# A change to a kernel

A Trainium2 kernel in raw Bass. Each change is traced through the code before it is run; then its result is given, and at the end why.

## The inputs

From the reference program:

~~~python
kernel_name = 'mk_adj_resnorm_d4_adj_64_8d98d6'
~~~

The reference program's inputs, by name, type and shape:

~~~text
x: float32 [16, 1024, 64]
adj: int32 [16, 1024, 1024]
L0_gnn_W: float32 [64, 64]
L0_gnn_a: float32 [128]
L1_gnn_W: float32 [64, 64]
L1_gnn_a: float32 [128, 1]
L1_gnn_bias: float32 [1, 64]
L2_gnn_Wq: float32 [64, 512]
L2_gnn_bq: float32 [512]
L2_gnn_Wk: float32 [64, 512]
L2_gnn_bk: float32 [512]
L2_gnn_Wv: float32 [64, 512]
L2_gnn_bv: float32 [512]
L2_gnn_edge_bias: float32 [5, 8]
L2_gnn_Wp: float32 [512, 64]
L2_gnn_bp: float32 [64]
L3_gnn_lin_w: float32 [64, 64]
L3_gnn_lin_b: float32 [64]
L3_gnn_W_w: float32 [64, 128]
L3_gnn_a: float32 [64, 1]
~~~

## The kernel

This version passes the check below. Parts that the changes do not touch are left out, as marked.

~~~python
from contextlib import ExitStack
import concourse.bass as bass
from concourse import mybir
F32 = mybir.dt.float32
F32R = mybir.dt.float32r
BF16 = mybir.dt.bfloat16
I32 = mybir.dt.int32
ALU = mybir.AluOpType
ACT = mybir.ActivationFunctionType
AX = mybir.AxisListType
P = 128
B, N, F = 16, 1024, 64
NT = N // P
H, HP = 8, 4
TYPES = 5
HALF = N // 2
MASKED = -9.0e15
CODE = 2.0 ** -100
ALPHA = (0.2, 0.1, 0.2)
GAIN = tuple((1.0 - a) / a for a in ALPHA)
EPS = 1e-5
TILES2 = H * NT
STEPS2 = HP * NT
QUADS = STEPS2 // 2
MOVED = QUADS - 1
LAG = 5
# ... lines 27 to 32 stand in the diff
def extra_use(s):
    pair, t = divmod(s, NT)
    if t == 6 and pair:
        return ("heads", pair - 1)
    if pair + 1 < HP:
        return {3: ("q", 2 * pair + 2), 4: ("q", 2 * pair + 3), 5: ("vw", pair + 1)}.get(t)
    return None
def in_quad(n):
    s, h = divmod(n, 2)
    k, half = divmod(s, 2)
    return k, half, h, k < MOVED
def moved_before(k):
    return len(range(k % 4, k, 4))
MOVES = tuple(len(range(r, MOVED, 4)) for r in range(4))
def ahead_uses():
    uses = []
    for layer in range(2):
        uses += [("column", 1), ("values", 1)] if layer else []
        uses += [("a", layer * NT + t) for t in range(NT)]
        uses += [("outA", layer), ("xTa", layer)]
    return uses + [("q", 0), ("q", 1), ("vw", 0)]
def layer2_uses(tail):
    uses = [("tile3", 0)] if tail else []
    for s in range(STEPS2):
        if extra_use(s):
            uses.append(extra_use(s))
        if tail and s == 1:
            uses.append(("out3", 0))
        uses += [("tile", n) for n in (2 * s, 2 * s + 1) if not in_quad(n)[3]]
    return uses + [("heads", HP - 1)]
def numbered(uses):
    return {name: n for n, name in enumerate(uses)}
FIRST = numbered(ahead_uses() + layer2_uses(False))
BODY = numbered([("xT2", 0), ("v3", 0)] + ahead_uses() + layer2_uses(True))
# ... lines 67 to 72 left out
def side_work(u, ahead):
    act = dve = pe = 0.0
    T, kk = divmod(u, 16)
    act += {2: 1.0}.get(u, 0.0) + (1.3 if T and kk == 4 else 0.0) + (0.6 if T == NT // 2 + 1 and kk == 2 else 0.0)
    dve += {3: 1.2}.get(u, 0.0) + (1.6 if T and kk == 3 else 0.0) + (1.2 if T and kk == 6 else 0.0)
    pe += {0: 0.4, 3: 0.4}.get(kk, 0.0) + (1.0 if T and kk == 14 else 0.0)
# ... lines 79 to 81 left out
    if layer < 2:
        tiles = v < 4 * NT
        act += (1.1 if v % 4 == 2 and tiles else 0.0) + (1.3 if v % 4 == 0 and 4 <= v <= 4 * NT else 0.0)
        act += {28: 0.6, 43: 0.6, 47: 0.6, 55: 1.0 + 2.0 * layer}.get(v, 0.0)
        dve += (1.2 if v % 4 == 1 and 5 <= v <= 4 * NT + 1 else 0.0) + (1.3 if v % 4 == 3 and tiles else 0.0)
        dve += {46: 3.4, 48: 4.0, 51: 0.8 + 0.8 * layer}.get(v, 0.0)
        pe += (0.9 if v % 4 == 0 and tiles else 0.0) + {17: 1.8, 25: 1.8, 33: 1.8, 41: 1.8, 44: 1.0, 53: 1.0}.get(v, 0.0)
    act += {58: 1.0, 62: 0.8, SPAN + 59: 1.0, SPAN + 63: 1.0}.get(u, 0.0)
    dve += {59: 1.2, SPAN + 56: 1.2, SPAN + 60: 1.2, SPAN + 64: 1.2}.get(u, 0.0)
    dve += 1.2 if u % 10 == 3 and u < 80 else 0.0
    pe += {56: 1.8, 60: 1.8, SPAN + 57: 1.1, SPAN + 58: 1.8, SPAN + 61: 1.1, SPAN + 64: 1.1}.get(u, 0.0)
# ... lines 93 to 109 left out
def build(nc, x, xT, adj, W0, W0T, a0T, W1, W1T, a1T, bias1, WqT, bq, WkT, bk, WvT, bv, edge_bias, Wp, bp,
          lin_w, lin_wT, lin_b, W_wT, a3, out):
    with ExitStack() as ctx:
        def sb(name, shape, dt=F32):
            return ctx.enter_context(nc.sbuf_tensor(name, shape, dt))
        def sem(name):
            return ctx.enter_context(nc.semaphore(name))
        psum = ctx.enter_context(nc.psum_tensor("psum", [P, 8, HALF], F32))
        def banks(first):
            return psum[:, first:first + 2, :].rearrange("p a b -> p (a b)")
# ... lines 120 to 200 left out
        def quad_of(first):
            return work[:, first:first + 4, :].rearrange("p a b -> p (a b)")
        blocks = [quad_of(8), quad_of(12)]
        quadT = [quad_of(4), quad_of(16), spare[:]]
# ... lines 205 to 218 left out
        s_setup = sem("s_setup")
        s_vec = sem("s_vec")
        s_typed = sem("s_typed")
        s_pool = sem("s_pool")
        s_xin = sem("s_xin")
        s_xin_free = sem("s_xin_free")
        s_adj = [sem(f"s_adj{i}") for i in range(2)]
        s_adj_free = sem("s_adj_free")
        s_mask_next = sem("s_mask_next")
        s_first_mask = sem("s_first_mask")
        s_mask = sem("s_mask")
        s_top = sem("s_top")
        s_top_all = sem("s_top_all")
        s_flag = sem("s_flag")
        s_turned = sem("s_turned")
        s_turn_free = sem("s_turn_free")
        s_hi_a = sem("s_hi_a")
        s_relu_a = sem("s_relu_a")
        s_probs_a = sem("s_probs_a")
        s_blocks_a = sem("s_blocks_a")
        s_moved_a = sem("s_moved_a")
        s_pv_a = sem("s_pv_a")
        s_copied_a = sem("s_copied_a")
        s_min_a = sem("s_min_a")
        s_elu_a = sem("s_elu_a")
        s_var_a = sem("s_var_a")
        s_rstd_a = sem("s_rstd_a")
        s_xn_a = sem("s_xn_a")
        s_xTa = sem("s_xTa")
        s_column0 = sem("s_column0")
        s_column0_read = sem("s_column0_read")
        s_values0 = sem("s_values0")
        s_values0_read = sem("s_values0_read")
        s_beta = sem("s_beta")
        s_beta4 = sem("s_beta4")
        s_scores = sem("s_scores")
        s_relu = sem("s_relu")
        s_leaky = sem("s_leaky")
# ... lines 257 to 262 stand in the diff
        s_acc = sem("s_acc")
        s_accA = sem("s_accA")
        s_var2 = sem("s_var2")
        s_rstd2 = sem("s_rstd2")
        s_xn2 = sem("s_xn2")
        s_side = sem("s_side")
        s_side_act = sem("s_side_act")
        s_side_dve = sem("s_side_dve")
        s_ucol_dve = sem("s_ucol_dve")
        s_ring_act = sem("s_ring_act")
        s_ring_dve = sem("s_ring_dve")
        s_ring_free = sem("s_ring_free")
        s_top3 = sem("s_top3")
        s_probs3 = sem("s_probs3")
        s_blocks3 = sem("s_blocks3")
        s_moved3 = sem("s_moved3")
        s_pv3 = sem("s_pv3")
        s_copied3 = sem("s_copied3")
        s_min3 = sem("s_min3")
        s_elu3 = sem("s_elu3")
        s_var3 = sem("s_var3")
        s_rstd3 = sem("s_rstd3")
        s_xn3 = sem("s_xn3")
        s_store = sem("s_store")
        SETUP = 19
        FROM_ONE = (s_turn_free, s_turned, s_ring_free, s_store)
        ONE = 1
        first = (FIRST, 0)
        def body(g):
            return (BODY, len(FIRST) + g * len(BODY))
        last = (LAST, len(FIRST) + (B - 1) * len(BODY))
        def fill(eng, it, name):
            eng.wait_ge(s_turn_free, ONE + it[1] + it[0][name])
        def filled(eng, it, name):
            eng.wait_ge(s_turned, ONE + it[1] + it[0][name] + 1)
        def in_sbuf(eng, it, name):
            eng.wait_ge(s_turn_free, ONE + it[1] + it[0][name] + 1)
        block = ctx.enter_context(nc.Block())
        loads = []
        @block.sync
        def _(sp):
            def load(dst, src):
                loads.append(1)
                with nc.allow_non_contiguous_dma(reason="small constants"):
                    sp.dma_start(dst, src).then_inc(s_load, 16)
            def ready(sem_, value):
                if not isinstance(value, int):
                    value = sp.to_reg(value)
                    sp.wait_ge(s_setup, SETUP)
                sp.wait_ge(sem_, value)
            def load_x(g):
                sp.dma_start(x_in[:], x[bass.ds(g, 1)].rearrange("a (t p) f -> p (a t) f", p=P)).then_inc(s_xin, 16)
                sp.dma_start(xT_in, xT[bass.ds(g, 1)].rearrange("a f n -> f (a n)")).then_inc(s_xin, 16)
            def load_adj(g, t):
                sp.dma_start(adj_in[:, t % 2, :],
                             adj[bass.ds(g, 1), t * P:(t + 1) * P, :].rearrange("a p j -> p (a j)")).then_inc(s_adj[t % 2], 16)
            def next_adj(g, t):
# ... lines 320 to 328 stand in the diff
            def move_quads(g, more, tail):
                ready(s_moved_a, (g * NT + NT) * MOVE_DONE)
                if more:
                    ready(s_xin_free, g + 1)
                    load_x(g + 1)
                    next_adj(g + 1, 0)
                    next_adj(g + 1, 1)
                for k in range(MOVED):
                    ready(s_blocks, g * 4 * MOVED + 4 * k + 4)
                    if k >= 3:
                        ready(s_pv, g * QUADS + k - 2)
                    if k == 0 and tail is not None:
                        ready(s_pv3, tail * NT + NT)
# ... lines 342 to 348 stand in the diff
            def move_pair(g, m):
                ready(s_blocks_a, g * 2 * NT + 2 * m + 2)
                if m or not_first(g):
                    ready(s_pv_a, g * NT + m)
                move(pairA_T.rearrange("p (a y) -> p a y", a=4), blocksA[m % 2], s_moved_a)
            def move_tile(g, T):
                ready(s_blocks3, g * (NT - 1) + T + 1)
                if T:
                    ready(s_pv3, g * NT + T)
                move(tile3T.rearrange("p (a y) -> p a y", a=4), blocks3, s_moved3)
            def copy_mask():
                sp.dma_start(mask[:], mask_next[:]).then_inc(s_mask, 16)
            def layer3(g):
                move_pair(g + 1, 0)
                move_pair(g + 1, 1)
                move_tile(g, 0)
                move_pair(g + 1, 2)
                move_pair(g + 1, 3)
                move_tile(g, 1)
                move_tile(g, 2)
                move_tile(g, 3)
                move_pair(g + 1, 4)
                move_pair(g + 1, 5)
                move_tile(g, 4)
                move_pair(g + 1, 6)
                move_pair(g + 1, 7)
                move_tile(g, 5)
                move_tile(g, 6)
                ready(s_ring_free, ONE + g * GROUPS + GROUPS - 15)
                copy_mask()
            def store(g):
                ready(s_xn3, g * 2 + 2)
                sp.dma_start(out[bass.ds(g, 1)].rearrange("a (t p) f -> p (a t) f", p=P), yout[:]).then_inc(s_store, 16)
            load(WS[:, 0, 0:F], W0)
# ... lines 383 to 415 left out
            with sp.Fori(0, B - 2) as g:
                layer3(g)
                move_quads(g + 1, True, g)
            layer3(B - 2)
            move_quads(B - 1, False, B - 2)
            for T in range(NT - 1):
                move_tile(B - 1, T)
            store(B - 1)
            sp.wait_ge(s_store, ONE + 16 * B)
        LOADED = 16 * len(loads)
        @block.tensor
        def _(pe):
# ... lines 428 to 443 left out
            pe.wait_ge(s_setup, SETUP)
            pe.wait_ge(s_const, 6)
            def both_ready(free, sem_, value):
                if not isinstance(value, int):
                    free, value = pe.to_reg(free), pe.to_reg(value)
                    pe.wait_ge(s_setup, SETUP)
                pe.wait_ge(s_turn_free, free)
                pe.wait_ge(sem_, value)
            def turn_rows(src, width=P):
                for t in range(NT):
                    mm = pe.transpose(turn[0:width, t * P:(t + 1) * P], src(t), ident[:])
                return mm
            def from_xT(dst, weights, src=xTa):
                for c in range(2):
                    mm = pe.matmul(dst[:, c * HALF:(c + 1) * HALF], weights, src[:, c * HALF:(c + 1) * HALF],
# ... lines 459 to 466 left out
            def make_values(dst, src, w):
                for j in range(NT):
                    mm = pe.matmul(dst[:, j * P:j * P + w.shape[1]], src[:, j * P:(j + 1) * P], w, start=True, stop=True)
# ... lines 470 to 510 left out
            def pv_pair(g, m):
# ... lines 512 to 518 left out
                pe.wait_ge(s_moved_a, (g * NT + m + 1) * MOVE_DONE)
                src = pairA_T.rearrange("p (a b t i) -> p b a t i", a=4, t=2, i=32)
                cols = slice(HALF + p % 2 * 2 * P, HALF + p % 2 * 2 * P + 2 * P)
                for j in range(NT):
                    half = slice(F * (j % 2), F * (j % 2) + F)
                    dst = outT[half, cols].rearrange("p (t a i) -> p a t i", t=2, a=4)
                    mm = pe.matmul(dst, values[layer][:, j, :], src[:, j, :, :, :], start=(j < 2), stop=(j >= NT - 2))
# ... lines 526 to 566 left out
            def slot_free(g, n, tail):
                if n >= 2:
                    pe.wait_ge(s_leaky, g * TILES2 + n - 1)
                elif tail is not None:
                    pe.wait_ge(s_probs3, tail * NT + NT - 1 + n)
            def scores(g, it, n, tail):
                slot = score[n % 2]
                s, h = divmod(n, 2)
                pair, t = divmod(s, NT)
                rows_ = slice(t * P, (t + 1) * P)
                if n == 0:
                    pe.wait_ge(s_mask, g * 16 + 16)
                if t == 0:
                    in_sbuf(pe, it, ("q", 2 * pair + h))
                slot_free(g, n, tail)
                for c in range(2):
                    cols = slice(c * HALF, (c + 1) * HALF)
                    pe.matmul(slot[:, cols], ident_b[:], mask[:, t, cols], start=True, stop=False)
                for k, left in enumerate((q_hi[:, pair % 2, h, rows_], q_lo[:, pair % 2, h, rows_])):
                    for c in range(2):
                        cols = slice(c * HALF, (c + 1) * HALF)
                        mm = pe.matmul(slot[:, cols], left, x_split[:, cols], start=False, stop=(k == 1))
                mm.then_inc(s_scores, 1)
            def turn_tile(g, it, n):
                fill(pe, it, ("tile", n))
                pe.wait_ge(s_probs, g * TILES2 + n + 1)
                turned(turn_rows(lambda t: probs[n % 4][:, t * P:(t + 1) * P]))
            def pv_quad(g, it, k, part_, tail):
                pair, tt = divmod(k, 4)
                if part_ == 0:
                    if tt == 0:
                        in_sbuf(pe, it, ("vw", pair))
                    if tt % 2 == 0 and pair:
                        pe.wait_ge(s_copied, g * 2 * HP + 2 * pair - (tt == 0))
                    if k == 0 and tail is not None:
# ... lines 602 to 608 stand in the diff
                    for h in range(2):
                        dst = outT[F * h:F * h + F, cols].rearrange("p (t a i) -> p a t i", t=2, a=4)
                        mm = pe.matmul(dst, vw[:, pair % 2, j, F * h:F * h + F],
                                       src[:, j, :, h, :].rearrange("p a (t i) -> p a t i", t=2),
                                       start=(j == 0), stop=(j == NT - 1))
                if part_ == 1:
                    mm.then_inc(s_pv, 1)
            def pv_last(it, half):
                in_sbuf(pe, it, ("tile", TILES2 - 3 + 2 * half))
                src = last_rows[half].rearrange("p (b a h i) -> p b a h i", a=4, h=2, i=32)
                cols = slice((NT - 2 + half) * P, (NT - 1 + half) * P)
                for j in range(NT):
                    for h in range(2):
                        mm = pe.matmul(outT[F * h:F * h + F, cols], vw[:, (HP - 1) % 2, j, F * h:F * h + F],
                                       src[:, j, :, h, :], start=(j == 0), stop=(j == NT - 1))
                if half == 1:
                    mm.then_inc(s_pv, 1)
            def turn_heads(g, it, pair):
                fill(pe, it, ("heads", pair))
                pe.wait_ge(s_copied, g * 2 * HP + 2 * pair + 2)
                turned(turn_rows(lambda t: heads_T[:, t * P:(t + 1) * P]))
            def layer2(g, it, tail):
                scores(g, it, 0, tail)
                if tail is not None:
                    turn_tile3(tail, it)
                scores(g, it, 1, tail)
                for s in range(STEPS2 - 1):
                    n = 2 * s
                    extra = extra_use(s)
                    scores(g, it, n + 2, tail)
                    if extra:
                        if extra[0] == "heads":
                            turn_heads(g, it, extra[1])
                        elif extra[0] == "q":
                            make_q(g, it, extra[1])
                        else:
                            make_vw(g, it, extra[1])
                    if tail is not None and s == 0:
                        in_sbuf(pe, it, ("tile3", 0))
                        pv_tile(tail, NT - 1)
                    if tail is not None and s == 1:
                        turn_out3(tail, it)
                    if s >= LAG:
                        pv_quad(g, it, (s - LAG) // 2, (s - LAG) % 2, tail)
                    if not in_quad(n)[3]:
                        turn_tile(g, it, n)
                    scores(g, it, n + 3, tail)
                    if not in_quad(n)[3]:
                        turn_tile(g, it, n + 1)
                pv_quad(g, it, MOVED - 2, 0, tail)
                turn_tile(g, it, TILES2 - 2)
                pv_quad(g, it, MOVED - 2, 1, tail)
                turn_tile(g, it, TILES2 - 1)
                pv_last(it, 0)
                pv_quad(g, it, MOVED - 1, 0, tail)
                pv_quad(g, it, MOVED - 1, 1, tail)
                pv_last(it, 1)
                turn_heads(g, it, HP - 1)
# ... lines 667 to 670 left out
            def pv_tile(g, T):
# ... lines 672 to 675 left out
                src = tile3T.rearrange("p (a b i) -> p b a i", a=4, i=32)
                for j in range(NT):
                    half = slice(F * (j % 2), F * (j % 2) + F)
                    dst = outT[half, T % 4 * P:(T % 4 + 1) * P].rearrange("p (a i) -> p a i", a=4)
                    mm = pe.matmul(dst, values[3][:, j, :], src[:, j, :, :], start=(j < 2), stop=(j >= NT - 2))
                mm.then_inc(s_pv3, 1)
# ... lines 682 to 685 left out
            def layer3(g, it, more):
                pe.wait_ge(s_leaky, g * TILES2 + TILES2)
                if more:
# ... lines 689 to 696 left out
                if more:
                    pe.wait_ge(s_values0_read, g + 2)
                from_xT(score[0], G_of(0)).then_inc(s_side, 1)
                if more:
# ... lines 701 to 704 left out
                for u in range(GROUPS):
# ... lines 706 to 733 left out
                    if T and kk == 14:
                        pe.wait_ge(s_moved3, (g * (NT - 1) + T) * MOVE_DONE)
                        pv_tile(g, T - 1)
                    if more:
                        ahead(g + 1, it, u)
            first_products(0)
            for u in range(GROUPS):
                ahead(0, first, u)
            layer2(0, first, None)
            with pe.Fori(0, B - 1) as g:
                layer3(g, body(g), True)
                layer2(g + 1, body(g), g)
            layer3(B - 1, last, False)
            turn_tile3(B - 1, last)
            in_sbuf(pe, last, ("tile3", 0))
            pv_tile(B - 1, NT - 1)
            turn_out3(B - 1, last)
        @block.scalar
        def _(act):
# ... lines 753 to 760 left out
            def values_copy(g, it, layer):
# ... lines 762 to 765 left out
                parts = (turn if layer else score[0]).rearrange("p (j c) -> p j c", c=P)
                act.activation(values[layer], parts[:, :, 0:F], ACT.Copy)
                act.activation(sbias[:].unsqueeze(2), parts[:, :, F:F + 1], ACT.Copy, scale=GAIN[layer])\
# ... lines 769 to 798 left out
            def q_high(it, h, count):
                filled(act, it, ("q", h))
                act.activation(q_hi[:, h // 2 % 2, h % 2, :], turn, ACT.Identity, bias=q_bias[:, h:h + 1])\
                   .then_inc(count, 1)
# ... lines 803 to 833 left out
            def relu(g, n):
# ... lines 835 to 838 left out
                if n >= 4:
                    act.wait_ge(s_blocks, g * 4 * MOVED + n - 3)
# ... lines 841 to 849 left out
            def copy_out(g, pair, c):
                if pair and c == 0:
                    act.wait_ge(s_acc, g * HP + pair + 1)
                act.wait_ge(s_pv, g * QUADS + 4 * pair + 2 * c + 2)
                cols = slice(c * HALF, (c + 1) * HALF)
                act.activation(heads_T[:, cols], outT[:, cols], ACT.Copy).then_inc(s_copied, 1)
            def layer2(g, it, tail):
                vw_copy(it, 0)
                if tail is not None:
                    exp3(tail, NT - 1)
                relu(g, 0)
                relu(g, 1)
                for s in range(STEPS2):
                    pair, t = divmod(s, NT)
                    n = 2 * s
                    more = s + 1 < STEPS2
                    extra = extra_use(s)
                    exps(g, n)
                    if more:
                        relu(g, n + 2)
                    if extra and extra[0] == "q":
                        q_high(it, extra[1], s_hi)
                    if extra and extra[0] == "vw":
                        vw_copy(it, extra[1])
                    exps(g, n + 1)
                    if more:
                        relu(g, n + 3)
                    if tail is not None and s == 0:
                        copy_out3(tail, 1)
                    if tail is not None and s == 4:
                        elu3(tail)
                    if t == 1 and pair:
                        copy_out(g, pair - 1, 0)
                    if t == 5 and pair:
                        copy_out(g, pair - 1, 1)
                copy_out(g, HP - 1, 0)
                copy_out(g, HP - 1, 1)
# ... lines 887 to 892 left out
            def copy_out3(g, c):
                if c == 0:
                    act.wait_ge(s_store, ONE + g * 16)
                act.wait_ge(s_pv3, g * NT + 4 * c + 4)
# ... lines 897 to 900 left out
            def layer3(g, it, more):
                if more:
# ... lines 903 to 909 left out
                src = score[0].rearrange("p (a b) -> p a b", b=32)
                act.activation(ucol[0:F, :, :], src[0:F, :, 0:16], ACT.Copy, scale=mag[0:F, 0:1]).then_inc(s_side_act, 1)
# ... lines 912 to 916 left out
                for u in range(GROUPS):
# ... lines 918 to 922 left out
                    for q in act_units(u, more):
# ... lines 924 to 929 left out
                    if more:
                        ahead(g + 1, it, u)
            column_high(0, first, 0)
            values_copy(0, first, 0)
            for u in range(GROUPS):
                ahead(0, first, u)
            layer2(0, first, None)
            with act.Fori(0, B - 1) as g:
                layer3(g, body(g), True)
                layer2(g + 1, body(g), g)
            layer3(B - 1, last, False)
            exp3(B - 1, NT - 1)
            copy_out3(B - 1, 1)
            elu3(B - 1)
        @block.vector
        def _(dve):
# ... lines 946 to 950 left out
            def ready(sem_, value):
                if not isinstance(value, int):
                    value = dve.to_reg(value)
                    dve.wait_ge(s_setup, SETUP)
                dve.wait_ge(sem_, value)
            setup_count = [0]
            def done(ins):
                setup_count[0] += 1
                ins.then_inc(s_setup, 1)
# ... lines 960 to 965 left out
            for l in range(2):
                done(dve.tensor_copy(WS[:, l, F:F + 1], psum[0:F, 0, 2 * l:2 * l + 1]))
                done(dve.tensor_copy(WD[:, l, :], psum[0:F, 0, 2 * l + 1:2 * l + 2].to_broadcast([F, P])))
            aq = psum[:, 1, :].rearrange("p (h f) -> p h f", h=H)
            for k in range(2):
                done(dve.tensor_scalar(Aq[:, :, k, :], aq, F ** -0.5, None, ALU.mult))
            done(dve.tensor_copy(Cv[:].rearrange("p a b -> p (a b)"), psum[:, 2, :]))
            link(dve.tensor_scalar(q_bias[:], psum[:, 5, 0:H], F ** -0.5, None, ALU.mult))
            done(dve.tensor_tensor(bp_b[:], bp_b[:], psum[:, 6, 0:F], ALU.add))
            link(dve.tensor_scalar(cbeta[:], psum[0:F + 1, 3, 0:H], GAIN[2] * F ** -0.5, None, ALU.mult))
            done(dve.scalar_tensor_tensor(out=cbeta[F:F + 1, :], in0=eb[F:F + 1, 1, :], scalar=GAIN[2],
                                          in1=cbeta[F:F + 1, :], op0=ALU.mult, op1=ALU.add))
            for s in range(2):
                for k in range(2):
                    done(dve.tensor_copy(G[:, s, k, :], psum[0:F + 1, 4, s * F:(s + 1) * F]))
            link(dve.tensor_tensor(delta[:], eb[:], eb[:, 1:2, :].to_broadcast([P, TYPES, H]), ALU.subtract))
            done(dve.tensor_scalar(delta[:], delta[:], GAIN[2], None, ALU.mult))
# ... lines 983 to 985 left out
            done(dve.scalar_tensor_tensor(out=mag[:], in0=a3_s[:], scalar=1.0 - ALPHA[2], in1=sgn[:], op0=ALU.mult,
                                          op1=ALU.mult))
            done(dve.tensor_copy(pick[0:F, 15:16], sgn[0:F, :]))
            done(dve.tensor_copy(pick[F:P, 31:32], sgn[F:P, :]))
            done(dve.tensor_scalar(lin3[0:F, :], sgn[0:F, 0:1].to_broadcast([F, P]),
                                   ALPHA[2] / (1.0 - ALPHA[2]), None, ALU.mult))
            done(dve.memset(neg_half[:], -0.5))
            assert setup_count[0] == SETUP, setup_count
            SETUP_STEPS = chain[0]
            dve.wait_ge(s_setup, SETUP)
# ... lines 996 to 1020 left out
            def blocks_a(g, m):
                if m % 2 == 0 and (m >= 4 or not_first(g)):
                    dve.wait_ge(s_moved_a, (g * NT + m // 2 - 1) * MOVE_DONE)
                dve.wait_ge(s_probs_a, g * 2 * NT + m + 1)
                dst = blocksA[m // 2 % 2].rearrange("p (c b t i) -> p c b t i", c=4, t=2, i=32)
                dve.transpose(dst[:, :, :, m % 2, :], by_part(probsA))\
                   .then_inc(s_blocks_a, 1)
            def single_out(it, name, y, low, sums, bias, res, done):
                single_read(it, name, y, sums)
                in_sbuf(dve, it, name)
                single_elu(y, low, bias, res, done)
# ... lines 1032 to 1036 left out
            def single_elu(y, low, bias, res, done):
                link(dve.tensor_tensor(y, y, rinv[:, 0:NT].unsqueeze(2).to_broadcast([P, NT, F]), ALU.mult))
                if bias is not None:
                    link(dve.tensor_tensor(y, y, bias[:].unsqueeze(1).to_broadcast([P, NT, F]), ALU.add))
                dve.tensor_scalar(low, y, 0.0, None, ALU.min).then_inc(done, 1)
# ... lines 1042 to 1059 left out
            def scaled_to(places, centred, done):
                for half in (slice(0, NT // 2), slice(NT // 2, NT)):
                    for dst in places:
                        ins = dve.tensor_tensor(dst[:, half, :], centred[:, half, :],
                                                rstd[:, half].unsqueeze(2).to_broadcast([P, NT // 2, F]), ALU.mult)
                    ins.then_inc(done, 1)
# ... lines 1066 to 1097 left out
                    dve.wait_ge(s_hi_a, g * HIS_A + 3)
                    dve.tensor_tensor(x_split[F:P, :], turn[F:P, :], x_split[F:P, :].bitcast(F32), ALU.subtract)\
                       .then_inc(s_turn_free, 1)
                if u == SPAN + 60:
                    q_low(it, 0, g)
                if u == SPAN + 64:
                    q_low(it, 1, g)
                if u % 10 == 3 and u < 80:
                    if u == 3:
                        dve.wait_ge(s_mask_next, g + 1)
                    top_of(u // 10)
                if u == 81:
                    dve.tensor_reduce(top_code[:, 0:1], top_codes[:], AX.X, ALU.max).then_inc(s_top, 1)
            def leaky(g, n, flagged):
                if not flagged:
                    ready(s_relu, g * TILES2 + n + 1)
                    dve.tensor_tensor_reduce(probs[n % 4], score[n % 2], probs[n % 4], -ALPHA[2], 3.0e38, ALU.add,
                                             ALU.min, least[:, n % 4:n % 4 + 1]).then_inc(s_leaky, 1)
                    return
                s, h = divmod(n, 2)
                pair, t = divmod(s, NT)
                head = 2 * pair + h
                scaled = probs[n % 4]
                ready(s_relu, g * TILES2 + n + 1)
                typed(dve.tensor_scalar(scaled, score[n % 2], GAIN[2], beta4[:, t, head:head + 1], ALU.mult, ALU.add))
                for k in range(2, TYPES):
                    for cols in (slice(0, HALF), slice(HALF, N)):
                        typed(dve.tensor_scalar(part, mask[:, t, cols], k * CODE, delta[:, k, head:head + 1],
                                                ALU.is_equal, ALU.mult))
                        typed(dve.tensor_tensor(scaled[:, cols], scaled[:, cols], part, ALU.add))
                typed(dve.scalar_tensor_tensor(out=scaled, in0=scaled, scalar=ALPHA[2], in1=scaled, op0=ALU.mult,
                                               op1=ALU.max))
                dve.tensor_tensor_reduce(scaled, scaled, scaled, -0.5 / GAIN[2], 3.0e38, ALU.add, ALU.min,
                                         least[:, n % 4:n % 4 + 1]).then_inc(s_leaky, 1)
# ... lines 1132 to 1139 stand in the diff
                    dve.transpose(dst[:, :, :, h, half, :], by_part(probs[n % 4]))\
                       .then_inc(s_blocks, 1)
                    return
                if h == 0 and half == 0:
                    dve.wait_ge(s_mask_next, g + 2)
                if h == 0 and half == 1:
                    dve.wait_ge(s_pv, g * QUADS + MOVED - 2)
                filled(dve, it, ("tile", n))
                dst = last_rows[half].rearrange("p (b a h i) -> p b a h i", a=4, h=2, i=32)
                dve.tensor_copy(dst[:, :, :, h, :], turn.rearrange("p (b a i) -> p b a i", a=4, i=32))\
                   .then_inc(s_turn_free, 1)
            def pair_times(by):
                dve.tensor_tensor(z2.rearrange("p t h f -> p (t h) f"),
                                  turn.rearrange("p (t f) -> p t f", f=F),
                                  by[:].unsqueeze(2).to_broadcast([P, 2 * NT, F]), ALU.mult).then_inc(s_turn_free, 1)
            def pair_out(g, it, pair):
                link(dve.reciprocal(rinv[:], rowsum[:, pair % 2, :]))
                if pair:
                    dve.wait_ge(s_acc, g * HP + pair + 1)
                filled(dve, it, ("heads", pair))
                pair_times(rinv)
            def layer2(g, it, flagged, tail):
                if tail is not None:
                    top_tile3(tail, NT - 1)
                leaky(g, 0, flagged)
                if tail is not None:
                    copy_tile3(it)
                leaky(g, 1, flagged)
                for s in range(STEPS2):
                    n = 2 * s
                    more = s + 1 < STEPS2
                    extra = extra_use(s)
                    if extra and extra[0] == "heads":
                        pair_out(g, it, extra[1])
                    if more:
                        leaky(g, n + 2, flagged)
                    if extra and extra[0] == "q":
                        q_low(it, extra[1], g)
                    turn_tile(g, it, n)
                    if more:
                        leaky(g, n + 3, flagged)
                    turn_tile(g, it, n + 1)
                    if tail is not None:
                        if s == 2:
                            out3_read(it)
                        if s == 3:
                            out3_elu(it)
                        if s == 5:
                            norm3_stats(tail)
                        if s == 6:
                            norm3_rest()
                        if s == 8:
                            final3(tail)
            def either_layer2(g, it, tail):
# ... lines 1194 to 1196 left out
                with dve.If(top_type > 1):
                    typed_base[:] = [g * TYPED, 0]
                    layer2(g, it, True, tail)
                    assert typed_base[1] == TYPED, typed_base
                with dve.Else():
                    chain[0] = links
                    layer2(g, it, False, tail)
# ... lines 1204 to 1208 left out
            def blocks_tile3(g, T):
                if T:
                    dve.wait_ge(s_moved3, (g * (NT - 1) + T) * MOVE_DONE)
# ... lines 1212 to 1227 left out
            def norm3_rest():
                norm_rest(yout[:], zb3, s_var3)
            def final3(g):
                dve.wait_ge(s_rstd3, g + 1)
                scaled_to((yout[:],), zb3, s_xn3)
            def layer3(g, it, more):
                link(dve.reciprocal(rinv[:], rowsum[:, (HP - 1) % 2, :]))
                dve.wait_ge(s_acc, g * HP + HP)
# ... lines 1236 to 1243 left out
                if more:
# ... lines 1245 to 1250 left out
                for u in range(GROUPS):
# ... lines 1252 to 1257 left out
                    for q in [q for q in range(4) if q not in act_units(u, more)]:
# ... lines 1259 to 1264 left out
                    if more:
                        ahead(g + 1, it, u)
            LINKS_A, LINKS_2, LINKS_2N, LINKS_3, LINKS_T = 15, HP - 1, 6, NT, 7
# ... lines 1268 to 1270 left out
            column_low(first, 0, 0)
            for u in range(GROUPS):
                ahead(0, first, u)
            either_layer2(0, first, None)
            assert chain[0] == LINKS_A + LINKS_2, chain
            with dve.Fori(0, B - 1) as g:
                chain[:] = [0, g * BODY_LINKS + FIRST_LINKS]
                layer3(g, body(g), True)
                either_layer2(g + 1, body(g), g)
                assert chain[0] == BODY_LINKS, chain
            chain[:] = [0, (B - 1) * BODY_LINKS + FIRST_LINKS]
            layer3(B - 1, last, False)
            top_tile3(B - 1, NT - 1)
# ... lines 1284 to 1286 left out
            norm3_stats(B - 1)
            norm3_rest()
            final3(B - 1)
        @block.gpsimd
        def _(pool):
# ... lines 1292 to 1306 left out
            pool.wait_ge(s_setup, SETUP)
            def convert(k, base, t):
                arrived = pool.to_reg((k * (NT // 2) + t // 2 + 1) * 16)
                before = pool.to_reg(base + 2 * t) if t else None
                pool.wait_ge(s_setup, SETUP)
                pool.wait_ge(s_adj[t % 2], arrived)
                if t:
                    pool.wait_ge(s_pool, before)
                pool.tensor_scalar(mask_next[:, t, :], adj_in[:, t % 2, :], float(TYPES - 1), CODE, ALU.min, ALU.mult)\
                    .then_inc(s_pool, 1)
                pool.tensor_scalar(no_edge[:], adj_in[:, t % 2, :], 0.0, MASKED, ALU.is_le, ALU.mult)\
                    .then_inc(s_adj_free, 1)
                pool.wait_ge(s_adj_free, k * NT + t + 1)
                pool.tensor_tensor(mask_next[:, t, :], mask_next[:, t, :], no_edge[:], ALU.add).then_inc(
                    s_mask_next if t == NT - 1 else s_pool, 1)
            def largest(g):
                at = pool.to_reg(g + 1)
                pool.wait_ge(s_setup, SETUP)
                pool.wait_ge(s_top, at)
                pool.partition_all_reduce(top_code[:, 1:2], top_code[:, 0:1], P, bass.bass_isa.ReduceOp.max)\
                    .then_inc(s_top_all, 1)
                pool.wait_ge(s_setup, SETUP)
                pool.wait_ge(s_top_all, at)
                pool.tensor_scalar(flag[:], top_code[:, 1:2], 0.0, 1.0 / CODE, ALU.max, ALU.mult)\
                    .then_inc(s_flag, 1)
            def inverse_deviation(var, done, count):
                pool.wait_ge(var, count)
                pool.tensor_tensor(rstd[:], rstd[:], neg_half[:], ALU.pow).then_inc(done, 1)
            CONV = 2 * NT - 1
            def add_pair(g, it, pair):
                for k in range(2):
                    if k == 0:
                        in_sbuf(pool, it, ("heads", pair))
                        pool.wait_ge(s_acc, g * HP + pair + 1)
                    else:
                        pool.wait_ge(s_accA, g * (HP - 1) + pair + 1)
                    pool.tensor_tensor(acc[:], acc[:], z2[:, :, k, :], ALU.add).then_inc(
                        s_accA if k == 0 else s_acc, 1)
            def ahead(g):
# ... lines 1346 to 1377 stand in the diff
        'edge_bias', 'Wp', 'bp', 'lin_w', 'lin_wT', 'lin_b', 'W_wT', 'a3']
def kernel(x, adj, L0_gnn_W, L0_gnn_a, L1_gnn_W, L1_gnn_a, L1_gnn_bias, L2_gnn_Wq, L2_gnn_bq, L2_gnn_Wk, L2_gnn_bk,
           L2_gnn_Wv, L2_gnn_bv, L2_gnn_edge_bias, L2_gnn_Wp, L2_gnn_bp, L3_gnn_lin_w, L3_gnn_lin_b, L3_gnn_W_w,
           L3_gnn_a):
    import numpy as np
    import concourse.bacc as bacc
    from concourse.bass_utils import run_bass_kernel_spmd
    def t(a):
        return np.ascontiguousarray(np.asarray(a).T)
    x = np.asarray(x)
    data = dict(
        x=x, xT=np.ascontiguousarray(x.transpose(0, 2, 1)), adj=adj,
        W0=L0_gnn_W, W0T=t(L0_gnn_W), a0T=t(np.asarray(L0_gnn_a).reshape(2, F)),
        W1=L1_gnn_W, W1T=t(L1_gnn_W), a1T=t(np.asarray(L1_gnn_a).reshape(2, F)), bias1=L1_gnn_bias,
        WqT=t(L2_gnn_Wq), bq=L2_gnn_bq, WkT=t(L2_gnn_Wk), bk=L2_gnn_bk, WvT=t(L2_gnn_Wv), bv=L2_gnn_bv,
        edge_bias=L2_gnn_edge_bias, Wp=L2_gnn_Wp, bp=L2_gnn_bp,
        lin_w=L3_gnn_lin_w, lin_wT=t(L3_gnn_lin_w), lin_b=L3_gnn_lin_b, W_wT=t(L3_gnn_W_w), a3=L3_gnn_a)
    nc = bacc.Bacc("TRN2", target_bir_lowering=False, num_devices=1, dynamic_dma_scratch_size=1024)
    arrays, args = {}, []
    for name in _INS:
        a = np.ascontiguousarray(data[name])
        arrays[f"in_{name}"] = a
        args.append(nc.dram_tensor(f"in_{name}", a.shape, mybir.dt.from_np(a.dtype), kind="ExternalInput").ap())
    args.append(nc.dram_tensor("out", (B, N, F), F32, kind="ExternalOutput").ap())
    build(nc, *args)
    r = run_bass_kernel_spmd(nc, [arrays], core_ids=[0])
    return r.results[0]["out"]
~~~

## The check

Each version is built for the chip and then run in the instruction-level simulator with its race detector on. The run must end, and the outputs must be finite and agree with the reference within bounds. A version can fail by a data race, a semaphore race, a deadlock, NaN or inf, wrong values, a read of memory that it has not written, or a refusal by the build. The simulator fills memory that was never written with NaN and refuses most reads of bytes that still belong to an earlier tile.

## Change 1, to the kernel above

~~~diff
--- before.py
+++ after.py
@@ -27,6 +27,8 @@
 GROUPS = NT * 16
 KEEP = 16
 MOVE_DONE = 16 * 16
+SP_DONE = 12 * 16
+REST_DONE = 4 * 16
 SPAN = 63
 HIS_A = 5
 HIS = H - 2 + 1
@@ -257,6 +259,7 @@
         s_probs = sem("s_probs")
         s_blocks = sem("s_blocks")
         s_moved = [sem(f"s_quad_moved{i}") for i in range(4)]
+        s_moved_rest = [sem(f"s_quad_moved_rest{i}") for i in range(4)]
         s_pv = sem("s_pv")
         s_copied = sem("s_copied")
         s_hi = sem("s_hi")
@@ -320,9 +323,9 @@
                 ready(s_adj_free, g * NT + t - 1)
                 load_adj(g, t)
             ADJ_AFTER = {2: (2,), 3: (3,), 4: (4,), 8: (5,), 10: (6,), 11: (7,)}
-            def move(dst, src, done):
+            def move(dst, src, done, turns=4):
                 parts = src.rearrange("p (c y) -> p c y", c=4)
-                for turn_ in range(4):
+                for turn_ in range(turns):
                     for a in range(4):
                         c = (a + turn_) % 4
                         sp.dma_start(dst[32 * c:32 * c + 32, a, :], parts[32 * a:32 * a + 32, c, :]).then_inc(done, 16)
@@ -342,7 +345,7 @@
                     dst = quadT[k % 3].rearrange("p (a y) -> p a y", a=4)
                     if k == 4 and tail is not None:
                         store(tail)
-                    move(dst, blocks[k % 2], s_moved[k % 4])
+                    move(dst, blocks[k % 2], s_moved[k % 4], 3)
                     if more:
                         for t in ADJ_AFTER.get(k, ()):
                             next_adj(g + 1, t)
@@ -602,7 +605,8 @@
                         pe.wait_ge(s_copied3, tail * 2 + 2)
                     if k == 2:
                         pe.wait_ge(s_beta4, g + 1)
-                    pe.wait_ge(s_moved[k % 4], g * (MOVES[k % 4] * MOVE_DONE) + (moved_before(k) + 1) * MOVE_DONE)
+                    pe.wait_ge(s_moved[k % 4], g * (MOVES[k % 4] * SP_DONE) + (moved_before(k) + 1) * SP_DONE)
+                    pe.wait_ge(s_moved_rest[k % 4], g * (MOVES[k % 4] * REST_DONE) + (moved_before(k) + 1) * REST_DONE)
                 src = quadT[k % 3].rearrange("p (a b h x) -> p b a h x", a=4, h=2, x=F)
                 cols = slice(2 * tt * P, 2 * tt * P + 2 * P)
                 for j in range(part_ * NT // 2, (part_ + 1) * NT // 2):
@@ -1132,8 +1136,9 @@
             def turn_tile(g, it, n):
                 k, half, h, moved = in_quad(n)
                 if moved and k >= 2 and half == 0 and h == 0:
-                    dve.wait_ge(s_moved[(k - 2) % 4],
-                                g * (MOVES[(k - 2) % 4] * MOVE_DONE) + (moved_before(k - 2) + 1) * MOVE_DONE)
+                    r, count = (k - 2) % 4, moved_before(k - 2) + 1
+                    dve.wait_ge(s_moved[r], g * (MOVES[r] * SP_DONE) + count * SP_DONE)
+                    dve.wait_ge(s_moved_rest[r], g * (MOVES[r] * REST_DONE) + count * REST_DONE)
                 if moved:
                     dve.wait_ge(s_probs, g * TILES2 + n + 1)
                     dst = blocks[k % 2].rearrange("p (c b h t i) -> p c b h t i", c=4, h=2, t=2, i=32)
@@ -1346,32 +1351,51 @@
                 inverse_deviation(s_var_a, s_rstd_a, g * 2 + 1)
                 largest(g)
                 inverse_deviation(s_var_a, s_rstd_a, g * 2 + 2)
-            def layer2(g, it, more):
+            def move_rest(g, k, tail):
+                filled_ = pool.to_reg(g * 4 * MOVED + 4 * k + 4)
+                free = pool.to_reg(g * QUADS + k - 2) if k >= 3 else None
+                before = None if tail is None else pool.to_reg({0: tail * NT + NT}.get(k, 1))
+                pool.wait_ge(s_setup, SETUP)
+                pool.wait_ge(s_blocks, filled_)
+                if free is not None:
+                    pool.wait_ge(s_pv, free)
+                if k == 0 and tail is not None:
+                    pool.wait_ge(s_pv3, before)
+                pool.wait_ge(s_setup, SETUP)
+                to = quadT[k % 3].rearrange("p (a y) -> p a y", a=4)
+                parts = blocks[k % 2].rearrange("p (c y) -> p c y", c=4)
+                for a in range(4):
+                    c = (a + 3) % 4
+                    pool.dma_start(to[32 * c:32 * c + 32, a, :], parts[32 * a:32 * a + 32, c, :])\
+                        .then_inc(s_moved_rest[k % 4], 16)
+            CONVERTED_AFTER = {0: 0, 1: 1, 4: 2, 5: 3, 6: 4, 9: 5, 11: 6, 13: 7}
+            def layer2(g, it, more, tail):
                 pool.wait_ge(s_xn_a, g * 4 + 4)
                 pool.tensor_tensor(acc[:], xdup[:, :, 0, :], bp_b[:].unsqueeze(1).to_broadcast([P, NT, F]), ALU.add)\
                     .then_inc(s_acc, 1)
-                for pair in range(HP):
-                    if more:
-                        if pair == 0:
-                            copied = pool.to_reg(g * 16 + 16)
-                            pool.wait_ge(s_setup, SETUP)
-                            pool.wait_ge(s_mask, copied)
-                        for t in ((0, 1, 2), (3, 4, 5), (6, 7), ())[pair]:
-                            convert(g + 1, g * CONV + 3, t)
-                    if pair + 1 < HP:
-                        add_pair(g, it, pair)
+                if more:
+                    copied = pool.to_reg(g * 16 + 16)
+                    pool.wait_ge(s_setup, SETUP)
+                    pool.wait_ge(s_mask, copied)
+                for k in range(MOVED):
+                    move_rest(g, k, tail)
+                    if k == 2 and tail is not None:
+                        inverse_deviation(s_var3, s_rstd3, tail + 1)
+                    if k % 4 == 3 and k > 4:
+                        add_pair(g, it, k // 4 - 1)
+                    if more and k in CONVERTED_AFTER:
+                        convert(g + 1, g * CONV + 3, CONVERTED_AFTER[k])
+                add_pair(g, it, HP - 2)
             ahead(0)
-            layer2(0, first, True)
+            layer2(0, first, True, None)
             with pool.Fori(0, B - 2) as g:
                 inverse_deviation(s_var2, s_rstd2, g + 1)
                 ahead(g + 1)
-                inverse_deviation(s_var3, s_rstd3, g + 1)
-                layer2(g + 1, body(g), True)
+                layer2(g + 1, body(g), True, g)
             inverse_deviation(s_var2, s_rstd2, B - 1)
             ahead(B - 1)
-            inverse_deviation(s_var3, s_rstd3, B - 1)
             pool.sem_inc(s_mask_next, 1)
-            layer2(B - 1, body(B - 2), False)
+            layer2(B - 1, body(B - 2), False, B - 2)
             inverse_deviation(s_var2, s_rstd2, B)
             inverse_deviation(s_var3, s_rstd3, B)
 _INS = ['x', 'xT', 'adj', 'W0', 'W0T', 'a0T', 'W1', 'W1T', 'a1T', 'bias1', 'WqT', 'bq', 'WkT', 'bk', 'WvT', 'bv',
~~~

### Trace

1. Hunks in order.
 - Constants `SP_DONE` = 192 and `REST_DONE` = 64 are added.
 - Four semaphores `s_moved_rest[0..3]` are added.
 - `move` gets `turns=4`. `move_quads` passes 3.
 - The PE wait in `pv_quad` and the DVE wait in `turn_tile` are each split into two.
 - Pool gains `move_rest`, which issues four DMAs per quad from `blocks[k % 2]` to `quadT[k % 3]`.
 - Pool `layer2` becomes a loop over k = 0..14, with converts, `add_pair` and the `s_var3` deviation placed inside it. The deviation between `ahead` and `layer2` goes.

2. Do the amounts add up? STEPS2 = 32, QUADS = 16, MOVED = 15. The old move was 4 × 4 × 16 = 256. SP now makes 3 × 4 × 16 = 192 and Pool 4 × 16 = 64. `MOVES` = (4, 4, 4, 3). At g = 1, k = 5, PE waits for 4·192 + 2·192 = 1152 and 4·64 + 2·64 = 384, which is six moves on residue 1 (1, 5, 9, 13, then 1, 5). `move_pair` and `move_tile` keep four turns and `MOVE_DONE`. Counts close.

3. Is the last quarter covered exactly? SP runs `turn_` 0..2 with c = (a + turn_) % 4. Pool uses c = (a + 3) % 4 with the same slices `to[32 * c:32 * c + 32, a, :]` and `parts[32 * a:32 * a + 32, c, :]`. All sixteen blocks are written once, on disjoint bytes. Both sides are the same views SP moved, so no cast appears. A Pool-issued SBUF-to-SBUF DMA is legal by the Trainium skill's page on DMA (plain copies may come from GpSimd).

4. Pool reads `blocks` after `pool.wait_ge(s_blocks, filled_)`, filled_ = 60g + 4k + 4. At k = 0 that is the four transposes of that quad. DVE rewrites the block at k + 2 only after `s_moved_rest[r]` at its full count. Across groups, k = 0 and 1 have no such wait. PE waited for quads 13 and 14 on both semaphores before `pv_last(it, 1)` and `turn_heads(g, it, HP - 1)`, and the next group's probabilities come long after that. Closed.

5. Pool writes `quadT[k % 3]`. For k >= 3 it waits for s_pv >= 16g + k - 2, so quad k - 3 has been read. For k = 0 with a tail it waits for `s_pv3` at tail·8 + 8. PE reaches that after all of the previous group's `pv_quad` and `pv_last`, so k = 1 and 2 inherit it by Pool's program order. If `tile3T` or `last_rows` share this space, that wait covers them. SP's opening `ready(s_moved_a, ...)` is absent on Pool, but s_blocks of the group needs scores, which need q from `ahead`, which needs every `pv_pair` and its `s_moved_a` wait. Closed.

6. Can a `s_moved_rest` wait be met by another quad's increments? Quad k + 4 on the same residue waits for s_blocks of k + 4, after DVE passed its wait for k (made at k + 2). It also waits for s_pv >= 16g + k + 2, after PE passed its wait for k. At the group turn the k = 0 wait on s_pv3 puts PE past quads 11..14. Each semaphore has one issuing queue. All waits are for the full total, as the skill's DMA page demands. Closed.

7. Pool now blocks inside its loop, so cycles must be tried. The adj loads come first. Converts 0..7 follow k = 0, 1, 4, 5, 6, 9, 11, 13. SP loads t = 2, 3, 4, 5, 6, 7 after k = 2, 3, 4, 8, 10, 11, each needing convert t - 2.
 - SP k = 2 needs convert 0 (Pool k = 0). SP k = 3 needs convert 1 (Pool k = 1).
 - SP k = 4 needs convert 2, at Pool k = 4, whose tile t = 2 was loaded at SP k = 2. Pool k = 4 itself needs s_blocks 20 and s_pv 2 only.
 - SP k = 8 needs convert 3 (Pool k = 5). SP k = 10 needs convert 4 (Pool k = 6). SP k = 11 needs convert 5 (Pool k = 9, tile loaded at SP k = 8).
 - Convert 6 at Pool k = 11 needs the load at SP k = 10; convert 7 at Pool k = 13 needs SP k = 11.
 No wait points forward.

8. `inverse_deviation(s_var3, s_rstd3, tail + 1)` after Pool k = 2. DVE runs `norm3_stats` at s = 5 and `norm3_rest` at s = 6. At s = 6 it begins quad 3 and waits for rests of quad 1, already issued. PE's pv at s = 5, 6 is quad 0, and quad 3's only at s = 11. So s_var3 rises without Pool k = 3. `final3` at s = 8 then gets s_rstd3, and SP's `store(tail)` before quad 4 follows. Had the deviation stayed before the loop, quad 2 on DVE would have waited for Pool's quad 0; it was moved, so that cycle is gone.

9. `add_pair(0)` comes after k = 7, whose s_blocks 32 means DVE finished s = 15, past `pair_out` 0 at s = 14. ACT's `copy_out(g, 1, 0)` at s = 17 needs that add; Pool k = 7 needs s_pv 5, from PE s = 14. `add_pair(1)` after k = 11 follows s = 22, and DVE needs it at s = 30. `add_pair(2)` comes after the loop, with heads 2 at s = 30. DVE at n = 60 waits for `s_mask_next` g + 2, from convert 7 at Pool k = 13; the final group has its `sem_inc`. No cycle.

10. What lost the old order after s_var3? The first write of `acc` and converts 0 and 1 now may run before the tail's norm 3. `acc` waits for `s_xn_a` at 4g + 4, raised in DVE's `layer3` loop after its `s_acc` wait and the layer-2 norm. Would norm 3's residual still be read from `acc`, or `zb3` share `no_edge`? Those lines (1212 to 1227, 1236 to 1243 and the views) are left out, and nothing printed places them there. The converts' `mask_next` is guarded by the `s_mask` wait, which now precedes the loop. This remains the open exposure.

11. Tail values and registers. `layer2(0, first, True, None)` makes `before` None and skips the s_pv3 wait. The loop gives tail g with group g + 1, the last call tail B - 2, matching SP's `move_quads`. `.get(k, 1)` is unused for k > 0. Each other register is used right after its making, as in `convert`.

12. Pool descriptors: `dynamic_dma_scratch_size=1024`. Each DMA is 32 contiguous runs, so four make 128 data pairs, besides the completion descriptors, spread over 16 partitions of ring at 16 bytes each: 1024 · 16 / 16 = 1024 entries per side. Few quads are in flight, since each waits for earlier ones. That fits, though how the builder accounts for it is not printed.

13. Weighing: counts, coverage, block and quad reuse, semaphore phases and waits all close on printed lines. The riskiest new access is Pool's DMA into `quadT[0]` at k = 0, closed by `pool.wait_ge(s_pv3, before)`. What remains is the earlier `acc` write against unseen readers. The forecast is that it passes.

Verdict before the run: it passes the check (chance of passing: 73 in 100).

### Result

The version passed the check.

## Why change 1 passed

A near version deadlocked:

~~~text
DeadlockException: Deadlock detected!
simulate(): machine quiescent with 38 timeline(s) still parked — deadlock:
  Core 0: PL waits for DVE, DVE waits for PL.
  The program has branches, so an instruction said to be still to come may never run.
  Core 0: PL is stuck at I-20780 (TensorTensor, kernel.py:1339): s_var3 (Sem176) is 0 and must be 
~~~

From that version to this one:

~~~diff
--- before.py
+++ after.py
@@ -1380,4 +1380,6 @@
                 for k in range(MOVED):
                     move_rest(g, k, tail)
+                    if k == 2 and tail is not None:
+                        inverse_deviation(s_var3, s_rstd3, tail + 1)
                     if k % 4 == 3 and k > 4:
                         add_pair(g, it, k // 4 - 1)
@@ -1390,9 +1392,7 @@
                 inverse_deviation(s_var2, s_rstd2, g + 1)
                 ahead(g + 1)
-                inverse_deviation(s_var3, s_rstd3, g + 1)
                 layer2(g + 1, body(g), True, g)
             inverse_deviation(s_var2, s_rstd2, B - 1)
             ahead(B - 1)
-            inverse_deviation(s_var3, s_rstd3, B - 1)
             pool.sem_inc(s_mask_next, 1)
             layer2(B - 1, body(B - 2), False, B - 2)
~~~

The riskiest point is Pool's in-order stream: it now carries part of every quad move and also the tail's deviation, while DVE needs both. DVE hands `s_var3` to `norm_rest` in `norm3_rest()`, called at s = 6. Earlier, at s = 4, `turn_tile` starts quad 2 and waits for quad 0's rest on `s_moved_rest[0]`.

The near version put `inverse_deviation(s_var3, s_rstd3, g + 1)` before `layer2`. Pool waited there having issued no rest of the new group. In the first loop pass DVE needs 256 + 64 = 320 on that semaphore and Pool had supplied 256. The message confirms the Pool half: a TensorTensor stuck with `s_var3` at 0, "PL waits for DVE, DVE waits for PL". That DVE stood at this `turn_tile` wait is likely; the message does not name it.

Here `if k == 2 and tail is not None:` places the wait after rests 0, 1 and 2. DVE's waits at s = 4 and s = 6 need only rests 0 and 1, so it reaches `norm3_rest()`. `s_rstd3` then rises before `final3` at s = 8. The deciding rule comes from the code: a wait on one engine must not precede the work its producer needs from that engine. With all four turns on SP, the old Pool wait held back no move that `s_var3` needs.

The trace in hindsight. The forecast was right. Step 8 decided it: it placed `s_var3` at s = 6, found DVE's need there already issued, and named the near version's cycle, "quad 2 on DVE would have waited for Pool's quad 0". Steps 7 and 9 closed the other new Pool waits, and their counts recompute. Step 9 is incomplete: it names DVE at s = 30 for `add_pair(1)`, while ACT's `copy_out(g, 2, 0)` needs it first, at s = 25. Pool's k = 11 needs DVE only through s = 23, so that wait closes too. Step 10 left the earlier `acc` write open because lines are left out; the pass settles that doubt for the check. Step 12's descriptor-ring arithmetic took `dynamic_dma_scratch_size=1024` as bytes per partition, which nothing printed states; the build accepted the kernel, but ring behaviour on a chip is not run.

To carry over. When part of a transfer moves to another engine's in-order stream, check each wait already on that stream: its producer must be able to reach the increment using only transfers issued before that wait. Check the latest place too, here before `final3` needs `s_rstd3`.
